# A change to a kernel

A Trainium2 kernel in Tile. Each change is traced through the code before it is run; then its result is given, and at the end why.

## The inputs

From the reference program:

~~~python
kernel_name = 'mk_prb_d1_jaxref_r4_e641d0'
_drawn_inputs = setup_inputs
def setup_inputs(seed: int=0):
    np.random.seed(seed)
    _w = jnp.asarray
    def _L0_attn_setup():
        import jax, jax.numpy as jnp
        import numpy as np
        B, S, H, NH = (1, 1024, 256, 16)
        DH = H // NH
        def _split_heads(x):
            b, s, h = x.shape
            return jnp.transpose(x.reshape(b, s, NH, DH), (0, 2, 1, 3))
        key = jax.random.key(seed)
        ks = jax.random.split(key, 9)
        sc = 0.02
        return {'queries': jax.random.normal(ks[0], (B, S, H), jnp.float32), 'keys': jax.random.normal(ks[1], (B, S, H), jnp.float32), 'values': jax.random.normal(ks[2], (B, S, H), jnp.float32), 'Wq_w': jax.random.normal(ks[3], (H, H), jnp.float32) * sc, 'Wq_b': jax.random.normal(ks[4], (H,), jnp.float32) * sc, 'Wk_w': jax.random.normal(ks[5], (H, H), jnp.float32) * sc, 'Wk_b': jax.random.normal(ks[6], (H,), jnp.float32) * sc, 'Wv_w': jax.random.normal(ks[7], (H, H), jnp.float32) * sc, 'Wv_b': jax.random.normal(ks[8], (H,), jnp.float32) * sc}
    _L0_attn_in = _L0_attn_setup()
    def _L0_ffn_setup():
        import jax, jax.numpy as jnp
        import numpy as np
        MAX_VAL = 100.0
        key = jax.random.key(seed)
        k1, k2, k3 = jax.random.split(key, 3)
        B, S, D_IN, D_OUT = (4, 2048, 256, 256)
        x = jax.random.normal(k1, (B, S, D_IN), dtype=jnp.float32)
        weights = jax.random.normal(k2, (D_OUT, D_IN), dtype=jnp.float32)
        scale = jnp.ones((D_OUT,), dtype=jnp.float32)
        bias = jax.random.normal(k3, (D_OUT,), dtype=jnp.float32)
        return {'x': x, 'weights': weights, 'scale': scale, 'bias': bias}
    _L0_ffn_in = _L0_ffn_setup()
    _d = {'L0_attn_queries': _L0_attn_in['queries'], 'L0_attn_keys': _L0_attn_in['keys'], 'L0_attn_values': _L0_attn_in['values'], 'L0_attn_Wq_w': _L0_attn_in['Wq_w'], 'L0_attn_Wq_b': _L0_attn_in['Wq_b'], 'L0_attn_Wk_w': _L0_attn_in['Wk_w'], 'L0_attn_Wk_b': _L0_attn_in['Wk_b'], 'L0_attn_Wv_w': _L0_attn_in['Wv_w'], 'L0_attn_Wv_b': _L0_attn_in['Wv_b'], 'L0_ffn_weights': _L0_ffn_in['weights'], 'L0_ffn_scale': _L0_ffn_in['scale'], 'L0_ffn_bias': _L0_ffn_in['bias']}
    _x0 = _d['L0_attn_queries']
    _d['L0_attn_queries'] = jax.random.normal(jax.random.fold_in(jax.random.key(seed), 1), (16, 1024, 256), dtype=_x0.dtype)
    del _x0
    return _d
def setup_inputs(seed=0):
    import zlib
    import numpy as np
    out = dict(_drawn_inputs(seed))
    spreads = {'L0_ffn_scale': (1.0, 0.2)}
    factors = {'L0_attn_keys': 8.0,
     'L0_attn_values': 8.0,
     'L0_attn_Wq_w': 8.0,
     'L0_attn_Wq_b': 8.0,
     'L0_attn_Wk_w': 8.0,
     'L0_attn_Wk_b': 55.889,
     'L0_attn_Wv_w': 8.0,
     'L0_attn_Wv_b': 64.0}
    for name, (base, spread) in spreads.items():
        noise = np.random.default_rng([zlib.crc32(name.encode()), seed]).standard_normal(out[name].shape)
        drawn = base * np.exp(spread * noise) if base else spread * noise
        out[name] = jnp.asarray(drawn.astype(out[name].dtype))
    for name, factor in factors.items():
        out[name] = (out[name] * factor).astype(out[name].dtype)
    return out
~~~

## The kernel

This version passes the check below. Lines that stand in the diff are not repeated here, as marked.

~~~python
from contextlib import ExitStack
import concourse.bass as bass
import concourse.tile as tile
from concourse import mybir
from concourse.masks import make_identity
from concourse._compat import with_exitstack
F32 = mybir.dt.float32
F32R = mybir.dt.float32r
AF = mybir.ActivationFunctionType
ALU = mybir.AluOpType
AX = mybir.AxisListType
# ... lines 12 to 19 stand in the diff
        self._tc, self._engine = tc, engine
    def __getattr__(self, name):
        method = getattr(self._engine, name)
        def call(*args, **kwargs):
            return self._tc.keep_in_program_order(method(*args, **kwargs))
        return call
@with_exitstack
def kernel_body(
    ctx: ExitStack,
    tc: tile.TileContext,
    x_in: bass.AP,
    keysT: bass.AP,
    valuesT: bass.AP,
    wqT: bass.AP,
    bq: bass.AP,
    wkT: bass.AP,
    bk: bass.AP,
    wvT: bass.AP,
    bv: bass.AP,
    wfT: bass.AP,
    fscale: bass.AP,
    fbias: bass.AP,
    out: bass.AP,
    NB: int,
):
    nc = tc.nc
    S = 1024
    H = 256
    NH = 16
    DH = 16
    HALF = 512
    NTT = S // P
    NG = NH // 4
    NHG = NB * NG * 2
    NSTEP = NHG * NTT
    RMAX = 3 * DH
    RALL = RMAX + 2
    cp = ctx.enter_context(tc.tile_pool(name="cp", bufs=1))
    ld = ctx.enter_context(tc.tile_pool(name="ld", bufs=2))
    wk = ctx.enter_context(tc.tile_pool(name="wk", bufs=2))
    pr_ = ctx.enter_context(tc.tile_pool(name="probs", bufs=10))
    dr = ctx.enter_context(tc.tile_pool(name="dr", bufs=2, space=DRAM))
    ps = ctx.enter_context(tc.tile_pool(name="ps", bufs=3, space=PSUM))
    psm = ctx.enter_context(tc.tile_pool(name="psm", bufs=2, space=PSUM))
    psa = ctx.enter_context(tc.tile_pool(name="psa", bufs=1, space=PSUM))
    pe = InOrder(tc, nc.tensor)
    ve = InOrder(tc, nc.vector)
    ac = InOrder(tc, nc.scalar)
    sy = InOrder(tc, nc.sync)
# ... lines 69 to 79 stand in the diff
        queue.dma_start(
# ... lines 81 to 207 stand in the diff
            jj = hb * 2 + j2
            n = 0
# ... lines 210 to 221 stand in the diff
            acc,
            fsc.unsqueeze(1).to_broadcast([P, 2, H]),
            ALU.mult,
        )
    def residual(b, e, xn, y):
        xt = x_tiles[b, e]
        po.tensor_tensor(y, y, fbi.unsqueeze(1).to_broadcast([P, 4, H]), ALU.add)
        po.tensor_scalar(y, y, -100.0, 100.0, ALU.max, ALU.min)
# ... lines 230 to 256 stand in the diff
    def run_due(step):
        for k in sorted(agenda):
            if k <= step:
                for fn, args in agenda.pop(k):
# ... lines 261 to 279 stand in the diff
            bx["y"] = wk.tile([P, 4, H], F32, name="y", bufs=1)
# ... lines 281 to 318 stand in the diff
        b, g = divmod(bg, NG)
        pr, jj = divmod(t, 4)
        if t == 0 and part == 0:
            mts[hg] = wk.tile([P, 2, 2, 4, 2], F32, name="mt")
        t_q = QB[b, g]
        mp = psm.tile([P, 2, HALF], F32, name="mp")
        for par in range(2):
# ... lines 326 to 337 stand in the diff
        m1 = wk.tile([P, 16], F32, name="m1")
        ve.tensor_reduce(m1, mt.rearrange("p a c j t -> p (a c j) t"), AX.X, ALU.max)
        return m1
    def c_path(hg, m1):
        bg, e = divmod(hg, 2)
        b, g = divmod(bg, NG)
        tp = ps.tile([16, P], F32, name="ps")
        pe.transpose(tp, m1, ident)
        ch = wk.tile([16, 2, P], F32R, name="ch")
        ac.mul(ch[:, 0], tp, -1.0)
# ... lines 348 to 363 stand in the diff
        bg, e = divmod(hg, 2)
        b, g = divmod(bg, NG)
        pr, par = divmod(j, 2)
# ... lines 367 to 374 stand in the diff
        pt = pr_.tile([P, HALF], F32, name="pt")
        ac.activation(pt, sp, AF.Exp, scale=0.25)
        probs[n, j] = pt
# ... lines 378 to 384 stand in the diff
                    probs.pop((n, j)),
                    start=(t == 0),
                    stop=(t == NTT - 1),
                    tile_position=(0, j * 32),
                )
    avs = {}
    numer = {}
    rzb = {}
    def av_evac(hg):
        bg, e = divmod(hg, 2)
        if e == 0:
            avs[bg] = wk.tile([P, S], F32, name="avs")
        ac.copy(
            avs[bg][:, e * HALF : (e + 1) * HALF].rearrange("q (p jj) -> q jj p", jj=4),
            avp.rearrange("q (jj p) -> q jj p", jj=4),
        )
    def norm_gather(bg):
        b, g = divmod(bg, NG)
        m, gp = divmod(g, 2)
        a = avs.pop(bg)
        if gp == 0:
            numer[b, m] = wk.tile([P, S], F32, name="numer", bufs=1)
            rzb[b, m] = wk.tile([P, S], F32, name="rzb", bufs=1)
        nt = numer[b, m]
        z = wk.tile([P, 32], F32, name="z")
        for j in range(4):
            sy.dma_start(
                z[j * 32 : (j + 1) * 32],
# ... lines 413 to 421 stand in the diff
        ve.reciprocal(rz, zs.pop(bg))
        rd = dr.tile([4, S], F32, name="rd")
        sy.dma_start(rd.rearrange("j (q s) -> (j q) s", s=32), rz)
        rds[bg] = rd
    def norm_bcast(bg):
        b, g = divmod(bg, NG)
# ... lines 428 to 544 stand in the diff
            return
        m_unit(k, part)
        if part == 1:
            if k % NTT == NTT - 1:
# ... lines 549 to 555 stand in the diff
    def a_next(n):
        if not 0 <= n < NSTEP:
            return
        av_unit(n)
# ... lines 560 to 581 stand in the diff
                c_next()
            elif c == "D":
                run_due(dd.pop(0))
    run_due(NSTEP + 100)
    assert not agenda
_INS = [
    "L0_attn_queries",
    "L0_attn_keys",
    "L0_attn_values",
    "L0_attn_Wq_w",
    "L0_attn_Wq_b",
    "L0_attn_Wk_w",
    "L0_attn_Wk_b",
    "L0_attn_Wv_w",
    "L0_attn_Wv_b",
    "L0_ffn_weights",
    "L0_ffn_scale",
    "L0_ffn_bias",
]
_TRANSPOSED = {
    "L0_attn_keys",
    "L0_attn_values",
    "L0_attn_Wq_w",
    "L0_attn_Wk_w",
# ... lines 606 to 611 stand in the diff
        args.append(
            nc.dram_tensor(name, a.shape, mybir.dt.from_np(a.dtype), kind="ExternalInput").ap()
        )
    args.append(
        nc.dram_tensor("out_0_dram", (nb, 1024, 256), F32, kind="ExternalOutput").ap()
    )
    with tile.TileContext(nc) as tc:
        kernel_body(tc, *args, nb)
def kernel(**inputs):
    import numpy as np
    import concourse.bacc as bacc
    from concourse.bass_utils import run_bass_kernel_spmd
    nc = bacc.Bacc("TRN2", target_bir_lowering=False, num_devices=1)
    arrays = {}
    for name in _INS:
# ... lines 627 to 632 stand in the diff
    return r.results[0]["out_0_dram"]
~~~

## The check

Each version is built for the chip and then run in the instruction-level simulator with its race detector on. The run must end, and the outputs must be finite and agree with the reference within bounds. A version can fail by a data race, a semaphore race, a deadlock, NaN or inf, wrong values, a read of memory that it has not written, or a refusal by the build. The simulator fills memory that was never written with NaN and refuses most reads of bytes that still belong to an earlier tile. Tile gives a tile its slot at its first write; tiles of one tag take their slots in the order in which the code first writes them, while other ready work may be reordered; a deadlock over slots is found when the kernel is built.

## Change 1, to the kernel above

~~~diff
--- before.py
+++ after.py
@@ -12,8 +12,10 @@
 PSUM = bass.MemoryType.PSUM
 DRAM = bass.MemoryType.DRAM
 P = 128
-LEAD = 12
-PATTERN = "DSASMSMSDCSASMSMS"
+LEAD = 10
+EXTRA = 4
+PATTERN = "DSMSMSSADCSMSMSSA"
+RAMP = "DSMSMSSADCSMSMSSMA"
 AV_LAG = 1
 class InOrder:
     def __init__(self, tc, engine):
@@ -69,11 +71,20 @@
     po = InOrder(tc, nc.gpsimd)
     ident = cp.tile([P, P], F32, name="ident")
     make_identity(nc, ident)
+    pick_z = cp.tile([P, 4 * DH], F32, name="pick_z")
+    pick_n = cp.tile([P, 4 * DH], F32, name="pick_n")
+    def make_picks():
+        cols = ident.rearrange("k (j r) -> k j r", r=32)
+        for t, src in (
+            (pick_z, cols[:, :, DH : DH + 1].to_broadcast([P, 4, DH])),
+            (pick_n, cols[:, :, 0:DH]),
+        ):
+            po.tensor_copy(t.rearrange("k (j d) -> k j d", d=DH), src)
     nhalf = cp.tile([P, 4], F32, name="nhalf")
     po.memset(nhalf, -0.5)
     def column(src, name):
         t = cp.tile([P, 2], F32, name=name)
-        ac.dma_start(t, src.rearrange("(m p) -> p m", p=P))
+        sy.dma_start(t, src.rearrange("(m p) -> p m", p=P))
         return t
     def load_x(b, e, queue):
         t = ld.tile([P, 4, H], F32, name="xres", bufs=4)
@@ -81,127 +92,179 @@
             t, x_in[b, e * HALF : (e + 1) * HALF, :].rearrange("(p jj) c -> p jj c", jj=4)
         )
         return t
-    def fetch_w(src, queue, name, bufs):
-        raw = wk.tile([P, 2, H], F32, name=name, bufs=bufs)
-        queue.dma_start(raw, src.rearrange("(k p) o -> p k o", p=P))
-        return raw
-    def split_w(raw, parts):
-        ve.tensor_copy(parts[0], raw)
-        ve.tensor_tensor(parts[1], raw, parts[0].bitcast(F32), ALU.subtract)
-        return parts
-    def fetch_T(src, e, queue, raw):
+    def fetch_w(src, raw):
+        sy.dma_start(raw, src.rearrange("(k p) o -> p k o", p=P))
+    def fetch_T(src, e, raw):
+        sy.dma_start(
+            raw, src.rearrange("(k p) s -> p k s", p=P)[:, :, e * HALF : (e + 1) * HALF]
+        )
+    def split(raw, hi, lo, hi_eng, lo_eng):
         for k in range(2):
-            queue.dma_start(raw[k], src[k * P : (k + 1) * P, e * HALF : (e + 1) * HALF])
-    def split_T(raw, hi, lo, lo_eng):
-        for k in range(2):
-            ac.copy(hi[k], raw[k])
-            lo_eng.tensor_tensor(lo[k], raw[k], hi[k].bitcast(F32), ALU.subtract)
+            (hi_eng.copy if hi_eng is ac else hi_eng.tensor_copy)(hi[k], raw[:, k])
+            lo_eng.tensor_tensor(lo[k], raw[:, k], hi[k].bitcast(F32), ALU.subtract)
         return hi, lo
     def halves(t):
         return [t[:, 0], t[:, 1]]
     def spare():
         t = pr_.tile([P, HALF], F32R, name="pt")
         return t
-    def spare_w():
-        return [spare().rearrange("p (k o) -> p k o", k=2) for _ in range(2)]
     PRODS = ((0, 0), (0, 1), (1, 0))
-    def proj_T(w, xT, bias, m, dst, fast):
+    def proj_T(w, xT, bias, m, dst, engs):
         acc = ps.tile([P, HALF], F32, name="ps")
         n = 0
         for a, c in PRODS:
             for k in range(2):
                 pe.matmul(
-                        acc,
-                        w[a][:, k, m * P : (m + 1) * P],
-                        xT[c][k],
-                        start=(n == 0),
-                        stop=(n == 5),
-                    )
+                    acc,
+                    w[a][k][:, m * P : (m + 1) * P],
+                    xT[c][k],
+                    start=(n == 0),
+                    stop=(n == 5),
+                )
                 n += 1
+        hi_eng, lo_eng = engs
         q32 = wk.tile([P, HALF], F32, name="q32")
         ac.activation(q32, acc, AF.Relu, bias=bias[:, m : m + 1])
-        if fast:
+        if hi_eng is ac:
             ac.activation(dst[:, 0], acc, AF.Relu, bias=bias[:, m : m + 1])
-            ve.tensor_tensor(dst[:, 1], q32, dst[:, 0].bitcast(F32), ALU.subtract)
+        elif hi_eng is ve:
+            ve.tensor_scalar(dst[:, 0], acc, bias[:, m : m + 1], 0.0, ALU.add, ALU.max)
         else:
-            po.tensor_copy(dst[:, 0], q32)
-            po.tensor_tensor(dst[:, 1], q32, dst[:, 0].bitcast(F32), ALU.subtract)
+            hi_eng.tensor_copy(dst[:, 0], q32)
+        lo_eng.tensor_tensor(dst[:, 1], q32, dst[:, 0].bitcast(F32), ALU.subtract)
     SEG_Q = (0, 1, 0)
     SEG_K = (0, 0, 1)
-    KB = cp.tile([P, NH // 2, 2, S], F32R, name="KB")
+    KB = cp.tile([P, 2, 2, 2, 2, 2, HALF], F32R, name="KB")
     V = cp.tile([P, NTT, NH, DH + 1], F32, name="V")
     avp = psa.tile([P, HALF], F32, name="avp")
-    QBS = [cp.tile([P, 2, S], F32R, name=f"QB{i}") for i in range(3)]
-    k_hl = dr.tile([2, H, S], F32, name="k_hl", bufs=1)
+    QBS = [cp.tile([P, 2, 2, HALF], F32R, name=f"QB{i}") for i in range(3)]
+    k_hl = dr.tile([2, 2, H, HALF], F32, name="k_hl", bufs=1)
     x_tiles = {}
-    def k_proj(e, m, fast=False):
-        kk = wk.tile([P, 2, HALF], F32R, name="qsp")
-        proj_T(WkT, kT[e], bkc, m, kk, fast)
+    def k_proj(e, m, engs=(po, po), stored=(0, 1)):
+        kk = wk.tile([P, 2, HALF], F32R, name="qsp", bufs=3)
+        proj_T(WkT, kT[e], bkc, m, kk, engs)
+        for h in stored:
+            hl_store(k_hl[:, e], kk, m, h)
+        return kk
+    def hl_store(dst, src, m, h):
+        r0 = m * P + h * 64
         sy.dma_start(
-            k_hl[:, m * P : (m + 1) * P, e * HALF : (e + 1) * HALF].rearrange("l p s -> p l s"),
-            kk.bitcast(F32),
-        )
-    def kb_load(m):
+            dst[:, r0 : r0 + 64].rearrange("l p s -> p l s"),
+            src[h * 64 : (h + 1) * 64].bitcast(F32),
+        )
+    def expand(dst, src, g, halves_, seg_of):
         for par in range(2):
+            r0 = g * 64 + par * 32
             for seg in range(3):
+                r = par * 64 + seg * DH
                 sy.dma_start(
-                    KB[
-                        par * 64 + seg * DH : par * 64 + (seg + 1) * DH,
-                        m * 4 : m * 4 + 4,
-                        par,
-                    ].bitcast(F32),
-                    k_hl[SEG_K[seg], m * P : (m + 1) * P].rearrange(
-                        "(hp par d) s -> par d hp s", par=2, d=DH
-                    )[par],
+                    dst(r, par).bitcast(F32),
+                    src[seg_of[seg], halves_, r0 : r0 + 32].rearrange(
+                        "e (d pr) s -> d e (pr s)", pr=2
+                    ),
                 )
-    def zero_rows(m):
-        for hp in range(m * 4, m * 4 + 4):
+    def kb_load(g, e0=0, e1=2):
+        def dst(r, par):
+            return KB[r : r + DH, par, g // 2, e0:e1, g % 2].rearrange(
+                "d e pr s -> d e (pr s)"
+            )
+        expand(dst, k_hl, g, slice(e0, e1), SEG_K)
+    def zero_rows(g):
+        for e in range(2):
             for par in range(2):
-                po.memset(KB[64 - par * 64 : 128 - par * 64, hp, par].bitcast(F32), 0.0)
-    def fill_pads():
-        ones = wk.tile([DH, S], F32, name="avs")
-        zeros = wk.tile([DH, S], F32, name="y", bufs=1)
-        po.memset(ones, 1.0)
-        po.memset(zeros, 0.0)
+                po.memset(
+                    KB[64 - par * 64 : 128 - par * 64, par, g // 2, e, g % 2].bitcast(F32), 0.0
+                )
+    def sel_tile(seg_of):
+        t = pr_.tile([P, 2, 2, P], F32R, name="pt")
+        ve.memset(t.bitcast(F32), 0.0)
+        cols = ident[:, 0:64].rearrange("k (par d pr) -> k par d pr", par=2, pr=2)
+        for pr in range(2):
+            for seg in range(3):
+                ve.tensor_copy(
+                    t[:, pr, seg_of[seg]].rearrange("k (par r) -> k par r", par=2)[
+                        :, :, seg * DH : (seg + 1) * DH
+                    ],
+                    cols[:, :, :, pr],
+                )
+        return t
+    def spread(sel, pr, hl):
+        acc = ps.tile([P, HALF], F32, name="ps")
+        for part in range(2):
+            pe.matmul(acc, sel[:, pr, part], hl[:, part], start=(part == 0), stop=(part == 1))
+        return acc
+    def k_spread(e, kk):
+        for pr in range(2):
+            acc = spread(sel_k, pr, kk)
+            ac.copy(KB[0:RMAX, 0, 0, e, 0, pr], acc[0:RMAX])
+            ve.tensor_copy(KB[64 : 64 + RMAX, 1, 0, e, 0, pr], acc[64 : 64 + RMAX])
+    def q_spread(qsp):
+        QB[0, 0] = QBS[0]
+        for pr in range(2):
+            acc = spread(sel_q, pr, qsp)
+            if pr == 0:
+                ac.copy(QBS[0][:, 0, pr], acc)
+            else:
+                ve.tensor_copy(QBS[0][:, 0, pr], acc)
+    def pad_tile(value):
+        t = pr_.tile([DH, HALF], F32, name="pt")
+        po.memset(t, value)
+        return t
+    def pad_keys(ones):
         for par in range(2):
-            r = par * 64 + RMAX
             sy.dma_start(
-                KB[r : r + DH, :, par].bitcast(F32),
-                ones.unsqueeze(1).to_broadcast([DH, NH // 2, S]),
+                KB[par * 64 + RMAX : (par + 1) * 64, par]
+                .rearrange("r m e g pr s -> r (m e g pr) s")
+                .bitcast(F32),
+                ones.unsqueeze(1).to_broadcast([DH, 16, HALF]),
             )
-            for qb in QBS:
-                sy.dma_start(
-                    qb[r : r + DH].bitcast(F32), zeros.unsqueeze(1).to_broadcast([DH, 2, S])
-                )
-    def ln_stats(b, e):
-        xt = x_tiles[b, e]
-        st = wk.tile([P, 4, 6], F32, name="bnst")
+    def pad_queries(i, zeros=None):
+        if zeros is None:
+            zeros = wk.tile([DH, HALF], F32, name="avs")
+            po.memset(zeros, 0.0)
+        for par in range(2):
+            sy.dma_start(
+                QBS[i][par * 64 + RMAX : (par + 1) * 64]
+                .rearrange("r e pr s -> r (e pr) s")
+                .bitcast(F32),
+                zeros.unsqueeze(1).to_broadcast([DH, 4, HALF]),
+            )
+    def ln_stats(b, e, jj):
+        bx = boxes.setdefault((b, e), {})
+        if jj == 0:
+            bx["st"] = wk.tile([P, 4, 6], F32, name="bnst")
+        ve.bn_stats(bx["st"][:, jj], x_tiles[b, e][:, jj])
+    def ln_scale(b, e):
+        bx = boxes[b, e]
         mv = wk.tile([P, 4, 2], F32, name="bnmv")
         for jj in range(4):
-            ve.bn_stats(st[:, jj], xt[:, jj])
-        for jj in range(4):
-            ve.bn_aggr(mv[:, jj], st[:, jj])
+            ve.bn_aggr(mv[:, jj], bx["st"][:, jj])
         vpe = wk.tile([P, 4], F32, name="vpe")
         po.tensor_scalar(vpe, mv[:, :, 1], 1e-5, None, ALU.add)
         rs = wk.tile([P, 4], F32, name="rs")
         po.tensor_tensor(rs, vpe, nhalf, ALU.pow)
-        return mv, rs
-    def ln_apply(b, e, mv, rs, fast):
+        bx["ln"] = mv, rs
+    def ln_apply(b, e, mv, rs, eng):
         xt = x_tiles[b, e]
         xn = wk.tile([P, 4, H], F32, name="xn")
         for jj in range(4):
-            (ve if fast else po).tensor_scalar(
+            eng.tensor_scalar(
                 xn[:, jj], xt[:, jj], mv[:, jj, 0:1], rs[:, jj : jj + 1], ALU.subtract, ALU.mult
             )
         return xn
-    def transposed(xn, xT, k):
+    def transposed(xn, xT, k, hi_eng, lo_eng):
         tp = ps.tile([P, HALF], F32, name="ps")
         for jj in range(4):
-            pe.transpose(
-                    tp[:, jj * P : (jj + 1) * P], xn[:, jj, k * P : (k + 1) * P], ident
-                )
-        ac.copy(xT[:, 0, k], tp)
-        ve.tensor_tensor(xT[:, 1, k], tp, xT[:, 0, k].bitcast(F32), ALU.subtract)
+            pe.transpose(tp[:, jj * P : (jj + 1) * P], xn[:, jj, k * P : (k + 1) * P], ident)
+        src = tp
+        if lo_eng is po:
+            src = wk.tile([P, HALF], F32, name="q32")
+            ac.copy(src, tp)
+        if hi_eng is ac:
+            ac.copy(xT[:, 0, k], tp)
+        else:
+            hi_eng.tensor_copy(xT[:, 0, k], src)
+        lo_eng.tensor_tensor(xT[:, 1, k], src, xT[:, 0, k].bitcast(F32), ALU.subtract)
     def ffn(xT, y, hb):
         acc = ps.tile([P, 2, H], F32, name="ps")
         for j2 in range(2):
@@ -210,12 +273,12 @@
             for c in range(2):
                 for k in range(2):
                     pe.matmul(
-                            acc[:, j2],
-                            xT[:, c, k, jj * P : (jj + 1) * P],
-                            WfT[:, k],
-                            start=(n == 0),
-                            stop=(n == 3),
-                        )
+                        acc[:, j2],
+                        xT[:, c, k, jj * P : (jj + 1) * P],
+                        WfT[:, k],
+                        start=(n == 0),
+                        stop=(n == 3),
+                    )
                     n += 1
         ve.tensor_tensor(
             y[:, hb * 2 : hb * 2 + 2],
@@ -230,27 +293,12 @@
         po.tensor_tensor(xt, xt, xn, ALU.add)
         po.tensor_tensor(xt, xt, y, ALU.add)
     q_hl = {}
-    def q_store(b, e, m, qsp):
-        if b not in q_hl:
-            q_hl[b] = dr.tile([2, H, S], F32, name="q_hl")
-        sy.dma_start(
-            q_hl[b][:, m * P : (m + 1) * P, e * HALF : (e + 1) * HALF].rearrange("l p s -> p l s"),
-            qsp.bitcast(F32),
-        )
     QB = {}
-    def qb_load(b, g, e0, e1):
-        if (b, g) not in QB:
-            QB[b, g] = QBS[(b * NG + g) % 3]
-        t = QB[b, g]
-        c0, c1 = e0 * HALF, e1 * HALF
-        for par in range(2):
-            for seg in range(3):
-                sy.dma_start(
-                    t[par * 64 + seg * DH : par * 64 + (seg + 1) * DH, :, c0:c1].bitcast(F32),
-                    q_hl[b][SEG_Q[seg], g * 64 : (g + 1) * 64, c0:c1].rearrange(
-                        "(pr par d) s -> par d pr s", par=2, d=DH
-                    )[par],
-                )
+    def qb_load(b, g, e0=0, e1=2):
+        QB[b, g] = QBS[(b * NG + g) % 3]
+        def dst(r, par):
+            return QB[b, g][r : r + DH, e0:e1].rearrange("d e pr s -> d e (pr s)")
+        expand(dst, q_hl[b], g, slice(e0, e1), SEG_Q)
     agenda = {}
     def at(step, fn, *args):
         agenda.setdefault(step, []).append((fn, args))
@@ -261,19 +309,31 @@
                     fn(*args)
     boxes = {}
     def st_stats(b, e):
-        boxes[b, e] = {"ln": ln_stats(b, e)}
-    def st_apply(b, e, fast=False):
+        for jj in range(4):
+            ln_stats(b, e, jj)
+        ln_scale(b, e)
+    def st_apply(b, e, eng=po):
         bx = boxes[b, e]
-        bx["xn"] = ln_apply(b, e, *bx["ln"], fast)
+        bx["xn"] = ln_apply(b, e, *bx["ln"], eng)
         bx["xT"] = wk.tile([P, 2, 2, HALF], F32R, name="xT")
-    def st_trans(b, e, k):
-        transposed(boxes[b, e]["xn"], boxes[b, e]["xT"], k)
-    def st_proj(b, e, m, fast=False):
+    def st_trans(b, e, k, engs=(po, po)):
+        transposed(boxes[b, e]["xn"], boxes[b, e]["xT"], k, *engs)
+    def st_proj(b, e, m, engs=(po, po), stored=(0, 1)):
         xT = boxes[b, e]["xT"]
-        qsp = wk.tile([P, 2, HALF], F32R, name="qsp")
+        qsp = wk.tile([P, 2, HALF], F32R, name="qsp", bufs=3)
         parts = [[xT[:, c, k] for k in range(2)] for c in range(2)]
-        proj_T(WqT, parts, bqc, m, qsp, fast)
-        q_store(b, e, m, qsp)
+        proj_T(WqT, parts, bqc, m, qsp, engs)
+        if b not in q_hl:
+            q_hl[b] = dr.tile([2, 2, H, HALF], F32, name="q_hl")
+        for h in stored:
+            hl_store(q_hl[b][:, e], qsp, m, h)
+        boxes[b, e]["qsp", m] = qsp
+        return qsp
+    def st_store(b, e, m):
+        sy.dma_start(
+            q_hl[b][:, e, m * P : (m + 1) * P].rearrange("l p s -> p l s"),
+            boxes[b, e].pop(("qsp", m)).bitcast(F32),
+        )
     def st_ffn(b, e, hb):
         bx = boxes[b, e]
         if hb == 0:
@@ -281,38 +341,35 @@
         ffn(bx["xT"], bx["y"], hb)
     def st_res(b, e):
         residual(b, e, boxes[b, e]["xn"], boxes[b, e]["y"])
-    def v_split(e):
-        parts = QBS[1 + e].rearrange("p a (k s) -> p a k s", k=2)
-        vT.append(split_T(v_raw[e], halves(parts[:, 0]), halves(parts[:, 1]), ve))
-    vT = []
-    def vprep(e):
+    v32s = {}
+    def vprep(e, hb):
         vt = vT[e]
-        for hb in range(2):
-            acc = ps.tile([P, 2, H], F32, name="ps")
-            for j2 in range(2):
-                tt = hb * 2 + j2
-                n = 0
-                for c, a in PRODS:
-                    for k in range(2):
-                        pe.matmul(
-                                acc[:, j2],
-                                vt[c][k][:, tt * P : (tt + 1) * P],
-                                WvT[a][:, k],
-                                start=(n == 0),
-                                stop=(n == 5),
-                            )
-                        n += 1
-            v32 = wk.tile([P, 2, H], F32, name="q32")
-            ac.copy(v32, acc)
-            po.tensor_tensor(v32, v32, bvr.unsqueeze(1).to_broadcast([P, 2, H]), ALU.add)
-            t0 = e * 4 + hb * 2
-            po.tensor_scalar(
-                V[:, t0 : t0 + 2, :, 0:DH],
-                v32.rearrange("p t (h d) -> p t h d", d=DH),
-                0.0,
-                None,
-                ALU.max,
-            )
+        acc = ps.tile([P, 2, H], F32, name="ps")
+        for j2 in range(2):
+            tt = hb * 2 + j2
+            n = 0
+            for c, a in PRODS:
+                for k in range(2):
+                    pe.matmul(
+                        acc[:, j2],
+                        vt[c][k][:, tt * P : (tt + 1) * P],
+                        WvT[a][k],
+                        start=(n == 0),
+                        stop=(n == 5),
+                    )
+                    n += 1
+        v32 = wk.tile([P, 2, H], F32, name="q32")
+        ac.copy(v32, acc)
+        po.tensor_tensor(v32, v32, bvr.unsqueeze(1).to_broadcast([P, 2, H]), ALU.add)
+        t0 = e * 4 + hb * 2
+        v32s[t0] = v32
+    def vrelu(e, hb):
+        t0 = e * 4 + hb * 2
+        ac.activation(
+            V[:, t0 : t0 + 2, :, 0:DH],
+            v32s.pop(t0).rearrange("p t (h d) -> p t h d", d=DH),
+            AF.Relu,
+        )
     def m_unit(nm, part):
         hg, t = divmod(nm, NTT)
         bg, e = divmod(hg, 2)
@@ -326,12 +383,12 @@
             r0 = par * 64
             pe.matmul(
                     mp[:, par],
-                    t_q[r0 : r0 + RMAX, pr, e * HALF + jj * P : e * HALF + (jj + 1) * P],
-                    KB[r0 : r0 + RMAX, g * 2 + pr, par, part * HALF : (part + 1) * HALF],
+                    t_q[r0 : r0 + RMAX, e, pr, jj * P : (jj + 1) * P],
+                    KB[r0 : r0 + RMAX, par, g // 2, part, g % 2, pr],
                     start=True,
                     stop=True,
                 )
-        ve.tensor_reduce(mts[hg][:, pr, :, jj, part], mp, AX.X, ALU.max)
+        ve.tensor_reduce(mts[hg][:, :, pr, jj, part], mp, AX.X, ALU.max)
     mts = {}
     def row_max(hg):
         mt = mts.pop(hg)
@@ -348,16 +405,15 @@
         ve.scalar_tensor_tensor(
             ch[:, 1], tp, -1.0, ch[:, 0].bitcast(F32), ALU.mult, ALU.subtract
         )
-        cd = dr.tile([2, 4, HALF], F32, name="cd")
-        sy.dma_start(cd.rearrange("l j (jj p) -> (j jj) l p", p=P), ch.bitcast(F32))
-        t_q = QB[b, g]
         for par in range(2):
-            sy.dma_start(
-                t_q[par * 64 + RMAX : par * 64 + RALL, :, e * HALF : (e + 1) * HALF].bitcast(
-                    F32
-                ),
-                cd.rearrange("l (pr par) s -> par l pr s", par=2)[par],
-            )
+            for part in range(2):
+                row = par * 64 + RMAX + part
+                sy.dma_start(
+                    QB[b, g][row : row + 1, e]
+                    .rearrange("o pr (jj p) -> o (pr jj) p", p=P)
+                    .bitcast(F32),
+                    ch[par * 8 : (par + 1) * 8, part].bitcast(F32),
+                )
     probs = {}
     def s_unit(n, j):
         hg, t = divmod(n, NTT)
@@ -367,8 +423,8 @@
         sp = ps.tile([P, HALF], F32, name="ps")
         pe.matmul(
                 sp,
-                KB[:, g * 2 + pr, par, t * P : (t + 1) * P],
-                QB[b, g][:, pr, e * HALF : (e + 1) * HALF],
+                KB[:, par, g // 2, t // 4, g % 2, pr, (t % 4) * P : (t % 4 + 1) * P],
+                QB[b, g][:, e, pr],
                 start=True,
                 stop=True,
             )
@@ -378,7 +434,7 @@
     def av_unit(n):
         hg, t = divmod(n, NTT)
         g = (hg // 2) % NG
-        for j in range(4):
+        for j in reversed(range(4)):
             pe.matmul(
                     avp[j * 32 : j * 32 + DH + 1],
                     V[:, t, g * 4 + j, :],
@@ -413,9 +469,8 @@
                 a[j * 32 + DH : j * 32 + DH + 1].rearrange("o (q s) -> o q s", s=32),
             )
         for j in range(4):
-            sy.dma_start(
-                nt[gp * 64 + j * DH : gp * 64 + (j + 1) * DH], a[j * 32 : j * 32 + DH]
-            )
+            r = gp * 64 + j * DH
+            sy.dma_start(nt[r : r + DH], a[j * 32 : j * 32 + DH])
         zs[bg] = z
     def norm_recip(bg):
         rz = wk.tile([P, 32], F32, name="rz")
@@ -428,117 +483,170 @@
         m, gp = divmod(g, 2)
         zt, rd = rzb[b, m], rds.pop(bg)
         for j in range(4):
-            sy.dma_start(
-                zt[gp * 64 + j * DH : gp * 64 + (j + 1) * DH],
-                rd[j : j + 1, :].to_broadcast([DH, S]),
-            )
-    def norm_finish(b, m):
-        nt, zt = numer.pop((b, m)), rzb.pop((b, m))
-        xt = x_tiles.pop((b, m)).rearrange("p jj c -> p (jj c)")
-        po.tensor_tensor(nt, nt, zt, ALU.mult)
-        po.tensor_tensor(nt, nt, xt, ALU.add)
-        sy.dma_start(
-            out[b, m * HALF : (m + 1) * HALF, :].rearrange("(p jj) c -> p (jj c)", jj=4), nt
-        )
+            r = gp * 64 + j * DH
+            sy.dma_start(zt[r : r + DH], rd[j : j + 1].to_broadcast([DH, S]))
+    def norm_finish(b, m, r0, r1):
+        nt, zt, xt = numer[b, m], rzb[b, m], x_tiles[b, m].rearrange("p jj c -> p (jj c)")
+        rows = slice(r0, r1)
+        po.tensor_tensor(nt[rows], nt[rows], zt[rows], ALU.mult)
+        po.tensor_tensor(nt[rows], nt[rows], xt[rows], ALU.add)
+        sy.dma_start(out_rows(b, m)[rows], nt[rows])
+    def out_rows(b, m):
+        return out[b, m * HALF : (m + 1) * HALF, :].rearrange("(p jj) c -> p (jj c)", jj=4)
     def normalize(n, bg):
         b, g = divmod(bg, NG)
         at(n + 1, norm_gather, bg)
         at(n + 4, norm_recip, bg)
         at(n + 6, norm_bcast, bg)
-        if g % 2 == 1:
-            at(n + 9, norm_finish, b, g // 2)
+        if bg == NB * NG - 2:
+            at(n + 9, norm_finish, b, g // 2, 0, 64)
+        elif g % 2 == 1:
+            at(n + 9, norm_finish, b, g // 2, 0, P)
+    def last_half(bg, e):
+        b, g = divmod(bg, NG)
+        m = g // 2
+        nt, zt, xt = numer[b, m], rzb[b, m], x_tiles[b, m].rearrange("p jj c -> p (jj c)")
+        zp = ps.tile([P, HALF], F32, name="ps")
+        np_ = ps.tile([P, HALF], F32, name="ps")
+        a = avs[bg][:, e * HALF : (e + 1) * HALF]
+        pe.matmul(zp[64:P], pick_z, a, start=True, stop=True)
+        pe.matmul(np_[64:P], pick_n, a, start=True, stop=True)
+        for c0, eng in ((0, po), (H, ve)):
+            cols = slice(e * HALF + c0, e * HALF + c0 + H)
+            y, z, x = nt[64:P, cols], zt[64:P, cols], xt[64:P, cols]
+            ve.reciprocal(z, zp[64:P, c0 : c0 + H])
+            ve.tensor_tensor(y, np_[64:P, c0 : c0 + H], z, ALU.mult)
+            eng.tensor_tensor(y, y, x, ALU.add)
+            sy.dma_start(out_rows(b, m)[64:P, cols], y)
     zs, rds = {}, {}
     ve.memset(avp, 1.0)
-    zero_rows(0)
-    x_tiles[0, 0] = load_x(0, 0, sy)
-    wk_raw = fetch_w(wkT, ac, "q32", 2)
+    def pair(name, bufs=2, dtype=F32):
+        t = wk.tile([P, 2, HALF], dtype, name=name, bufs=bufs)
+        return t
     k_raw = []
     for e in range(2):
-        raw = wk.tile([P, 2, HALF], F32, name="xn")
-        k_raw.append(halves(raw))
-    fetch_T(keysT, 0, sy, k_raw[0])
+        raw = ld.tile([P, 2, HALF], F32, name="xres", bufs=4)
+        k_raw.append(raw)
+    x_tiles[0, 0] = load_x(0, 0, sy)
+    wk_raw = wk.tile([P, 2, H], F32, name="q32")
+    wq_raw = wk.tile([P, 2, H], F32, name="q32")
+    fetch_w(wkT, wk_raw)
+    fetch_T(keysT, 0, k_raw[0])
     bkc = column(bk, "bkc")
+    fetch_w(wqT, wq_raw)
     bqc = column(bq, "bqc")
-    fetch_T(keysT, 1, sy, k_raw[1])
-    wq_raw = fetch_w(wqT, ac, "q32", 2)
-    x_tiles[0, 1] = load_x(0, 1, ac)
-    v_raw = []
-    for name in ("numer", "rzb"):
-        raw = wk.tile([P, 2, HALF], F32, name=name, bufs=1)
-        v_raw.append(halves(raw))
-    fetch_T(valuesT, 0, ac, v_raw[0])
-    wv_raw = fetch_w(wvT, ac, "y", 1)
-    fetch_T(valuesT, 1, ac, v_raw[1])
+    fetch_T(keysT, 1, k_raw[1])
+    v_raw = [pair("numer", 1), pair("rzb", 1)]
+    fetch_T(valuesT, 0, v_raw[0])
+    wv_raw = wk.tile([P, 2, H], F32, name="avs")
+    fetch_w(wvT, wv_raw)
+    x_tiles[0, 1] = load_x(0, 1, sy)
+    wk_parts = wk.tile([P, 2, 2, H], F32R, name="y", bufs=1)
+    wv_parts = wk.tile([P, 2, 2, H], F32R, name="avs")
+    wq_parts = cp.tile([P, 2, 2, H], F32R, name="WqT")
+    bvr = cp.tile([P, H], F32, name="bvr")
+    def parts_of(t):
+        return halves(t[:, 0]), halves(t[:, 1])
+    sel_k = sel_tile((0, 0, 1))
+    sel_q = sel_tile((0, 1, 0))
+    ones, zeros = pad_tile(1.0), pad_tile(0.0)
+    vT = []
+    def v_split(e, hi_eng, lo_eng):
+        vT.append(
+            split(v_raw[e], [spare(), spare()], [spare(), spare()], hi_eng, lo_eng)
+        )
+    st_stats(0, 0)
+    WkT = split(wk_raw, *parts_of(wk_parts), ac, ve)
+    kT = [split(k_raw[0], *parts_of(QBS[2]), ac, ve)]
+    st_apply(0, 0, ve)
+    WqT = split(wq_raw, *parts_of(wq_parts), ac, ve)
+    kk0 = k_proj(0, 0, (ac, ve), ())
+    st_trans(0, 0, 0, (ac, ve))
+    st_trans(0, 0, 1, (ac, ve))
+    k_spread(0, kk0)
+    sy.dma_start(bvr, bv.unsqueeze(0).to_broadcast([P, H]))
+    fetch_T(valuesT, 1, v_raw[1])
+    kT.append(split(k_raw[1], *parts_of(QBS[1]), ac, ve))
+    qsp0 = st_proj(0, 0, 0, (ac, ve), ())
+    kk1 = k_proj(1, 0, (ac, ve), ())
+    q_spread(qsp0)
+    k_spread(1, kk1)
+    hl_store(k_hl[:, 0], kk0, 0, 1)
+    hl_store(k_hl[:, 1], kk1, 0, 1)
+    hl_store(q_hl[0][:, 0], qsp0, 0, 1)
+    WvT = split(wv_raw, *parts_of(wv_parts), po, po)
+    st_stats(0, 1)
+    st_apply(0, 1, po)
+    v_split(0, ac, po)
+    po.memset(V[:, :, :, DH : DH + 1], 1.0)
     fsc = cp.tile([P, H], F32, name="fsc")
     fbi = cp.tile([P, H], F32, name="fbi")
-    bvr = cp.tile([P, H], F32, name="bvr")
-    ac.dma_start(bvr, bv.unsqueeze(0).to_broadcast([P, H]))
-    WkT = split_w(wk_raw, spare_w())
-    kT = [split_T(k_raw[0], [spare(), spare()], [spare(), spare()], ve)]
-    st_stats(0, 0)
-    zero_rows(1)
-    po.memset(V[:, :, :, DH : DH + 1], 1.0)
-    kT.append(split_T(k_raw[1], [spare(), spare()], [spare(), spare()], ve))
-    k_proj(0, 0, True)
-    st_apply(0, 0, True)
-    k_proj(1, 0, True)
-    kb_load(0)
-    WqT = split_w(wq_raw, [cp.tile([P, 2, H], F32R, name=f"WqT{a}") for a in range(2)])
-    st_trans(0, 0, 0)
-    st_trans(0, 0, 1)
-    st_stats(0, 1)
-    st_proj(0, 0, 0, True)
-    qb_load(0, 0, 0, 1)
-    st_apply(0, 1, True)
-    v_split(0)
-    st_trans(0, 1, 0)
-    st_trans(0, 1, 1)
-    wv_parts = wk.tile([P, 2, 2, H], F32R, name="avs")
-    WvT = split_w(wv_raw, halves(wv_parts))
-    st_proj(0, 1, 0, True)
-    qb_load(0, 0, 1, 2)
-    v_split(1)
-    vprep(0)
-    vprep(1)
     WfT = cp.tile([P, 2, H], F32R, name="WfT")
-    def late_loads():
-        wf_raw = wk.tile([P, 2, H], F32, name="q32")
-        sy.dma_start(wf_raw, wfT.rearrange("(k p) o -> p k o", p=P))
-        wf_s = wk.tile([P, 2, H], F32, name="q32")
-        ve.tensor_scalar(wf_s, wf_raw, 0.0, 2.0, ALU.is_ge, ALU.mult)
-        ve.tensor_scalar(WfT, wf_s, -1.0, None, ALU.add)
+    wf = []
+    def ffn_loads():
+        raw = wk.tile([P, 2, H], F32, name="avs")
+        fetch_w(wfT, raw)
+        wf.append(raw)
         for t, src in ((fsc, fscale), (fbi, fbias)):
             sy.dma_start(t, src.unsqueeze(0).to_broadcast([P, H]))
+    def ffn_signs():
+        w = wf[0]
+        po.tensor_scalar(w, w, 0.0, 2.0, ALU.is_ge, ALU.mult)
+        po.tensor_scalar(WfT, w, -1.0, None, ALU.add)
     L0 = -LEAD
-    at(L0 + 2, k_proj, 0, 1)
-    at(L0 + 3, fill_pads)
-    at(L0 + 4, k_proj, 1, 1)
-    at(L0 + 5, kb_load, 1)
-    at(1, late_loads)
-    at(3, st_proj, 0, 0, 1)
-    at(5, st_proj, 0, 1, 1)
-    at(7, st_ffn, 0, 0, 0)
-    at(9, st_ffn, 0, 0, 1)
-    at(10, st_res, 0, 0)
+    at(L0, kb_load, 1)
+    at(L0 + 2, st_trans, 0, 1, 0, (ac, po))
+    at(L0 + 2, st_trans, 0, 1, 1, (ac, po))
+    at(L0 + 3, pad_keys, ones)
+    at(L0 + 3, pad_queries, 0, zeros)
+    at(L0 + 4, st_proj, 0, 1, 0, (ac, po))
+    at(L0 + 4, qb_load, 0, 0, 1, 2)
+    at(L0 + 4, zero_rows, 0)
+    at(L0 + 5, v_split, 1, ac, po)
+    at(L0 + 6, ffn_loads)
+    at(L0 + 6, zero_rows, 1)
+    at(0, vrelu, 0, 0)
+    at(1, vrelu, 0, 1)
+    at(1, vprep, 1, 0)
+    at(1, vprep, 1, 1)
+    at(2, vrelu, 1, 0)
+    at(3, vrelu, 1, 1)
+    at(1, pad_queries, 1)
+    at(6, pad_queries, 2)
+    at(3, k_proj, 0, 1)
+    at(4, kb_load, 2)
+    at(5, kb_load, 3)
+    at(6, st_proj, 0, 0, 1)
+    at(8, st_proj, 0, 1, 1)
+    at(-1, ffn_signs)
+    at(10, st_ffn, 0, 0, 0)
+    at(12, st_ffn, 0, 0, 1)
+    at(13, st_res, 0, 0)
+    at(-2, zero_rows, 2)
     at(16, st_ffn, 0, 1, 0)
     at(18, st_ffn, 0, 1, 1)
     at(19, st_res, 0, 1)
+    at(2, zero_rows, 3)
+    at(60, make_picks)
     def fetch_x(b, e):
         x_tiles[b, e] = load_x(b, e, sy)
     def begin_batch(b):
         n0 = (b - 1) * 64
         for e in range(2):
-            n = n0 + (9 if b == 1 else 4) + (16 if b == 1 else 18) * e
-            at(n, fetch_x, b, e)
-            at(n + 3, st_stats, b, e)
-            at(n + 4, st_apply, b, e)
-            at(n + 8, st_trans, b, e, 0)
-            at(n + 9, st_trans, b, e, 1)
-            at(n + 11, st_proj, b, e, 0)
-            at(n + 13, st_proj, b, e, 1)
-            at(n + 15, st_ffn, b, e, 0)
-            at(n + 17, st_ffn, b, e, 1)
-            at(n + 18, st_res, b, e)
+            n = n0 + (11 if b == 1 else 4) + 18 * e
+            at(n - 2, fetch_x, b, e)
+            for jj in range(4):
+                at(n + 2 + jj, ln_stats, b, e, jj)
+            at(n + 6, ln_scale, b, e)
+            at(n + 6, st_apply, b, e)
+            at(n + 11, st_trans, b, e, 0)
+            at(n + 12, st_trans, b, e, 1)
+            for m in range(2):
+                at(n + 16 + 2 * m, st_proj, b, e, m, (po, po), ())
+                at(n + 18 + 2 * m, st_store, b, e, m)
+            at(n + 19, st_ffn, b, e, 0)
+            at(n + 21, st_ffn, b, e, 1)
+            at(n + 22, st_res, b, e)
     pend = {}
     def m_next(k, part):
         if k >= NSTEP:
@@ -549,7 +657,7 @@
                 pend[k // NTT] = row_max(k // NTT)
             nxt = k // 16 + 1
             if k % 16 == 11 and nxt < NB * NG:
-                qb_load(nxt // NG, nxt % NG, 0, 2)
+                qb_load(nxt // NG, nxt % NG)
     def c_next():
         for hg in list(pend):
             c_path(hg, pend.pop(hg))
@@ -560,22 +668,36 @@
         if n % NTT == NTT - 1:
             hg = n // NTT
             av_evac(hg)
-            if hg % 2 == 1:
+            if hg >= NHG - 2:
+                at(n + 1, last_half, hg // 2, hg % 2)
+            elif hg % 2 == 1:
                 normalize(n, hg // 2)
-    for n0 in range(-LEAD, NSTEP + AV_LAG, 2):
-        if 0 <= n0 < NSTEP - 64 and n0 % 64 == 0:
+    units = iter([(k, part) for k in range(NSTEP) for part in range(2)])
+    def m_token():
+        unit = next(units, None)
+        if unit:
+            m_next(*unit)
+    for k in range(LEAD):
+        run_due(k - LEAD)
+        m_token()
+        c_next()
+        m_token()
+    vprep(0, 0)
+    vprep(0, 1)
+    k_proj(1, 1, (ac, po))
+    for n0 in range(0, NSTEP + AV_LAG, 2):
+        if n0 < NSTEP - 64 and n0 % 64 == 0:
             begin_batch(n0 // 64 + 1)
-        ms = [(n0 + LEAD + i // 2, i % 2) for i in range(4)]
-        ss = [(n0 + i // 4, i % 4) for i in range(8)]
+        ss = [(n0 + i // 4, 3 - i % 4) for i in range(8)]
         aa = [n0 - AV_LAG, n0 + 1 - AV_LAG]
         dd = [n0, n0 + 1]
-        for c in PATTERN:
+        for c in RAMP if n0 < 2 * EXTRA else PATTERN:
             if c == "S":
                 n, j = ss.pop(0)
-                if 0 <= n < NSTEP:
+                if n < NSTEP:
                     s_unit(n, j)
             elif c == "M":
-                m_next(*ms.pop(0))
+                m_token()
             elif c == "A":
                 a_next(aa.pop(0))
             elif c == "C":
@@ -606,6 +728,12 @@
     "L0_attn_Wv_w",
     "L0_ffn_weights",
 }
+_PERMUTED = {
+    "L0_attn_Wq_w": (4, 1, 2, 2, 16),
+    "L0_attn_Wq_b": (4, 1, 2, 2, 16),
+    "L0_attn_Wk_w": (4, 1, 2, 2, 16),
+    "L0_attn_Wk_b": (4, 1, 2, 2, 16),
+}
 def build(nc, arrays, nb):
     args = []
     for name, a in arrays.items():
@@ -627,6 +755,10 @@
         a = np.asarray(inputs[name])
         if name in _TRANSPOSED:
             a = a.reshape(a.shape[-2:]).T
+        if name in _PERMUTED:
+            r = a.reshape(a.shape[:-1] + _PERMUTED[name])
+            r = np.moveaxis(r, (-2, -1, -4, -3), (-4, -3, -2, -1))
+            a = r.reshape(a.shape)
         arrays[f"in_{name}_dram"] = np.ascontiguousarray(a)
     build(nc, arrays, arrays["in_L0_attn_queries_dram"].shape[0])
     r = run_bass_kernel_spmd(nc, [arrays], core_ids=[0])
~~~

### Trace

**Step 1. Hunks in order.**
- Constants: LEAD is 10, EXTRA is 4, and there are new PATTERN and RAMP strings.
- `pick_z`, `pick_n` and `make_picks` are new, and the bias columns now load on `sy`.
- Split helpers: `fetch_w`, `fetch_T` and `split` are rewritten, `split` with engine arguments.
- `proj_T` takes `engs` and still allocates `q32`.
- KB, QBS, `k_hl` and `q_hl` get new shapes; `qsp` gets bufs=3; `hl_store`, `expand`, `sel_tile`, `spread`, `k_spread`, `q_spread` and the pad functions are new.
- Layer norm is cut into `ln_stats` and `ln_scale`; `transposed` may allocate `q32`.
- `vprep` is cut per half, and its ReLU moves to `vrelu` through the dictionary `v32s`.
- `m_unit`, `s_unit` and `c_path` use new indices; `c_path` drops the DRAM bounce.
- `av_unit` is reversed; `norm_finish` takes rows; `last_half` is new.
- The preamble, agenda and main loop are rewritten; `_PERMUTED` reorders Q and K weights on the host.

**Step 2. Weight permutation against `expand` and `sel_tile`.** The reshape gives axes (g, 1, pr, par, d). The moveaxis sends par, d, 1, pr to the last four places, so a column is g*64 + par*32 + d*2 + pr. `expand` takes `r0 = g * 64 + par * 32` and views 32 rows as `(d pr)`, which agrees. `sel_tile` views `ident[:, 0:64]` as `(par d pr)` and writes column par*64 + seg*16 + d. In `s_unit`, j = pr*2 + par, the original head order. These agree.

**Step 3. KB and QBS contents.** At the first unit, `m_unit(0, 0)`, rows 0..47 and 64..111 of KB for g=0 come from `k_spread(0, kk0)` and `k_spread(1, kk1)`, and QBS[0] e=0 comes from `q_spread`. The e=1 half arrives by `at(L0 + 4, qb_load, 0, 0, 1, 2)`, before k=8 needs it. `pad_queries(0)` runs at -7; `c_path(0)` is issued at k=8, step -2. For g=1, `hl_store` writes rows 64..127 before `kb_load(1)` at L0. No unwritten read appears here.

**Step 4. QBS as scratch.** `kT[0]` lies in QBS[2], `kT[1]` in QBS[1]. `k_proj(1, 1)` reads QBS[1] before the main loop, and `pad_queries(1)` comes at step 1. `k_proj(0, 1)` reads QBS[2] at step 3, and `pad_queries(2)` comes at 6. The load of (0,1) is at unit 23, the fourth M of the first RAMP, after step 1; that of (0,2) is at unit 55, at n0=14. The order is sound.

**Step 5. Tag `pt`, ten slots.** `sel_k`, `sel_q`, `ones`, `zeros` and four spares of `v_split(0)` make eight. `v_split(1)` at L0+5 needs four more: two are unused, and `sel_k` and `sel_q` are finished. Four probability tiles precede `vprep(1, ...)`; `ones`, `zeros` and the first four spares are free by then. This tag closes.

**Step 6. Tag `avs`, two slots.** `wv_raw` is released by `WvT = split(...)`; `ffn_loads` takes its slot. `ffn_signs` at -1 ends that use, and `pad_queries(1)` at step 1 can have it. `wv_parts` lives until `vprep(1, 1)`, also at step 1 and earlier in the list. This closes too.

**Step 7. Space.** Per partition, cp holds 109088 bytes, `xres` 16384 and `pt` 20480. The large wk tags (q32 4096, qsp 12288, xn 8192, xT 16384, y 4096, avs 8192, numer 4096, rzb 4096) hold 61440. Adding 2048 for `ch` and 1216 for small tiles gives 210656. The Trainium skill's SBUF page puts the usable size near 208 KiB, 212992 bytes. About 2.3 KB remain, so padding of a few small tiles fits.

**Step 8. Tag `q32`, two slots.** `wk = ... bufs=2` is unchanged, and neither `q32 = wk.tile([P, HALF], F32, name="q32")` nor `v32 = wk.tile([P, 2, H], F32, name="q32")` overrides it. The tag must follow the name: PSUM code shares `name="ps"` among `acc`, `tp` and `sp`, and three slots for each variable would exceed eight banks beside psm and avp.

In the preamble, `wk_raw` and `wq_raw` hold both slots. Their splits precede the first and second projection, and each later use ends within its own function.

How long does `v32` live now? `vprep` ends with `v32s[t0] = v32`, and the last reader is `vrelu`, whose instruction is `ac.activation(V[...], v32s.pop(t0)...)`. That reader is scheduled by `at(0, vrelu, 0, 0)` and `at(1, vrelu, 0, 1)`.

**Step 9. The trip between the two loops.** The lead loop runs `run_due(k - LEAD)` for k = 0..9, thus steps -10..-1, and no `vrelu` is among them. Then the code runs:

`vprep(0, 0)`: `ac.copy(v32, acc)` takes one q32 slot.
`vprep(0, 1)`: takes the other.
`k_proj(1, 1, (ac, po))`: `proj_T` issues `ac.activation(q32, acc, AF.Relu, ...)`, which needs a third.

The third can be placed only once tile (0,0) or tile (0,1) is released. Each release needs its `vrelu`, and those come from the first and second D of the main loop, after `k_proj(1, 1)`.

**Step 10. Can the scheduler escape by moving `vrelu` earlier?** `ac = InOrder(tc, nc.scalar)` passes every instruction through `keep_in_program_order`. Both the waiting activation and the releasing `vrelu` are on `ac`. So on ScalarE the activation must come before `vrelu(0, 0)`, while its slot needs `vrelu(0, 0)` to finish. This is a cycle. Moving V's ReLU from `po` to a later `ac` call forms it; no other engine can perform the release.

Could an earlier `q32` free a third place? The tag has only two slots, and both are taken by later first writes, so no.

**Step 11. Remaining places.** At step 1, `vrelu(0, 1)` precedes both `vprep(1, ...)` calls, and at step 3 `vrelu(1, 1)` precedes `k_proj(0, 1)`; these would be fine. `last_half` writes `zp[64:P]` with M = 64, and `po` there adds SBUF operands only. `pick_z` repeats ident column j*32+16, the row of the sum; `make_picks` at 60 is long before use. For `xres`, x(2,0) is fetched at 66, after x(0,0) is finished near 40. Nothing here is met before the slot cycle.

**Step 12. Weighing.** The cycle at `q32` is independent of timing: two live tiles in two slots, a third first write on ScalarE, and both releases behind it on ScalarE. Such a cycle is found when the kernel is built, before any value is computed. No refusal by operand or space was found ahead of it. The forecast is a deadlock over the `q32` slots at `k_proj(1, 1, (ac, po))`.

Verdict before the run: it deadlocks (chance of passing: 3 in 100).

### Result

The version deadlocked.

~~~text
DeadlockException: Deadlock detected!
Tile q32_503 (needed by I-504, InstActivation from kernel.py::26) is waiting for a slot of tag 'q32' (without tag= or offset=, a tile's tag is its name) of pool 'wk' (bufs=2); all of that tag's slots are held by q32_476, q32_492.
Tile ps_526 (needed by I-527, InstMatmult from kernel.py::26) is waiting for a slot of tag 'ps' (without tag= or offset=, a tile's tag is its name) of pool 'ps' (bufs=3); all of that tag's slots are held by ps_496, ps_510, ps_518.
If the tiles on a line above must be live at the same time, raise bufs= for their tag or give some of them another tag.
  line 763, in kernel: build(nc, arrays, arrays["in_L0_attn_queries_dram"].shape[0])
  line 746, in build: with tile.TileContext(nc) as tc:
~~~

## Trying a fix

Steps 9 and 10 found it. Likely q32_476 and q32_492 are the two `v32` tiles of `vprep(0, 0)` and `vprep(0, 1)`, and q32_503 is the projection's `q32`; the `ps` line follows. The projection must take its slot before either long-lived `v32`, keeping the deferred `vrelu` calls.

~~~diff
--- before.py
+++ after.py
@@ -683,7 +683,7 @@
         c_next()
         m_token()
+    k_proj(1, 1, (ac, po))
     vprep(0, 0)
     vprep(0, 1)
-    k_proj(1, 1, (ac, po))
     for n0 in range(0, NSTEP + AV_LAG, 2):
         if n0 < NSTEP - 64 and n0 % 64 == 0:
~~~

The projection's `q32` is released by its subtraction on `po`, ahead of both `vprep` additions there. The two `v32` tiles then fill the tag until `vrelu` at steps 0 and 1, with no first write of `q32` between. Steps 1 to 3 release before they reuse. No tile or byte is added, and `kT[1]` is still read before `pad_queries(1)`. The remaining risk is a build refusal, a space overflow or a race hidden by the deadlock. Chance of passing: 84 in 100.

The patched version passed the check.

The run confirms that the new order builds and passes; the patched version was not run on a chip. The patch cures the fault for the check. It gives up the place of `k_proj(1, 1, (ac, po))` behind both `vprep` calls, and keeps the late `vrelu` calls. "The projection must take its slot before either long-lived `v32`" is false: before the second is enough, or `vrelu(0, 0)` could move ahead of the projection.

## Why change 1 failed

The deciding rule is that a first write waits for a slot, and where every slot of its tag is held by a tile whose release is queued behind that write on the same in-order engine, no release comes. It comes from the two slots of `q32`, the order of the calls and the message.

Before the change, `vprep` did the ReLU at once with `po.tensor_scalar`, so no `v32` waited for a later scheduled call.

On a chip. The build stops while the instructions are being ordered, so no program exists and nothing reaches a chip.

The trace in hindsight. Steps 8 to 10 decided it, and they hold.

Step 10 leaned on `keep_in_program_order`, whose body is not printed; the message bears it out. Step 8's inference that the tag follows the name is confirmed by the message's own words. Step 7's assumption about padding was a guess; the patched version, which changes no tile size, builds. The `ps` line was not foreseen, but it is a consequence and not a second cause: the patched version passes with the three `ps` slots unchanged.

To carry over. When a change splits a function so that a tile is read by a later scheduled call, list every first write of that tag between the two and count the slots left. Where a first write finds none, check whether each release that could free one waits for that write, either behind it on the same in-order engine or through instructions on other engines. Here a late ReLU on `po` would have stood behind the projection's subtraction, which waits for the same `q32`.
